# A change to a kernel

A Trainium2 kernel in raw Bass. Each change is traced through the code before it is run; then its result is given, and at the end why.

## The inputs

From the reference program:

~~~python
kernel_name = 'mk_adaln_d1_jaxref_r8_2581e8'
~~~

The reference program's inputs, by name, type and shape:

~~~text
L0_attn_x: float32 [16, 512, 128]
L0_attn_Wq: float32 [128, 128]
L0_attn_bq: float32 [128]
L0_attn_Wk: float32 [128, 128]
L0_attn_bk: float32 [128]
L0_attn_Wv: float32 [128, 128]
L0_attn_bv: float32 [128]
L0_attn_Wo: float32 [128, 128]
L0_attn_bo: float32 [128]
L0_attn_ln_g: float32 [128]
L0_attn_ln_b: float32 [128]
L0_ffn_router_w: float32 [128, 8]
L0_ffn_w_in: float32 [8, 128, 128]
L0_ffn_b_in: float32 [8, 128]
L0_ffn_w_out: float32 [8, 128, 128]
L0_ffn_b_out: float32 [8, 128]
L0_c: float32 [16, 128]
L0_wmod: float32 [128, 768]
~~~

## The kernel

This version passes the check below. Parts that the changes do not touch are left out, as marked.

~~~python
from contextlib import ExitStack
import concourse.bass as bass
from concourse import mybir
F32 = mybir.dt.float32
F32R = mybir.dt.float32r
ALU = mybir.AluOpType
ACT = mybir.ActivationFunctionType
AX = mybir.AxisListType
P = 128
LN_EPS = 1e-5
# ... lines 11 to 22 stand in the diff
    with ExitStack() as ctx:
        def sb(name, shape, dt=F32):
            return ctx.enter_context(nc.sbuf_tensor(name, shape, dt))
        def sem(name):
            return ctx.enter_context(nc.semaphore(name))
# ... lines 28 to 38 left out
        NROW = NE + 3
        rows = sb("rows", [NROW, P])
        cols = sb("cols", [P, NROW])
# ... lines 42 to 50 left out
        win_hi = sb("win_hi", [P, NE, P], F32R)
        win_lo = sb("win_lo", [P, NE, P], F32R)
        wout = sb("wout", [P, NE, P])
# ... lines 54 to 61 stand in the diff
        wmod_sb = sb("wmod_sb", [P, NMOD, P])
        modT = sb("modT", [P, NB, 5])
        gsign_b = sb("gsign_b", [P, NB])
        gabs_b = sb("gabs_b", [P, NB])
        gsign_a = sb("gsign_a", [NB, P])
        gabs_a = sb("gabs_a", [NB, P])
        ga_rows = sb("ga_rows", [NB, 2, P])
        lnb_bc = sb("lnb_bc", [P, NB])
        attn_const = sb("attn_const", [NB, P])
        gates = sb("gates", [P, NB, 2, P])
        x_all = sb("x_all", [P, NB, T, P])
# ... lines 73 to 94 left out
        qT = sb("qT", [P, NTOK])
        v_sb = sb("v_sb", [P, T, P])
# ... lines 97 to 100 left out
        s3 = sb("s3", [P, P])
        outT = sb("outT", [P, NTOK])
        sq = sb("sq", [P, NTOK])
        wog = sb("wog", [P, P])
        ve_o = sb("ve_o", [P, T])
        rstd_o = sb("rstd_o", [P, T])
        st2 = sb("st2", [P, T, 6])
        mv2 = sb("mv2", [P, T, 2])
# ... lines 109 to 115 stand in the diff
        lg = sb("lg", [P, T, NE])
        top = sb("top", [P, T, 8])
        top2 = sb("top2", [P, T, 8])
        lg_cut = sb("lg_cut", [P, T, NE])
        lshift = sb("lshift", [P, T, NE])
        elg = sb("elg", [P, T, NE])
        esum = sb("esum", [P, T])
# ... lines 123 to 170 stand in the diff
        block = ctx.enter_context(nc.Block())
# ... lines 172 to 197 stand in the diff
            pool.memset(top2[:, :, :], 3.0e38).then_inc(s["const_set"], 1)
            pool.wait_ge(s["const_set"], 1)
            pool.affine_select(out=ident[:, :], in_=ident[:, :], compare_op=ALU.not_equal, fill=1.0, base=0,
                               pattern=[[-1, P]], channel_multiplier=1).then_inc(s["const_ready"], 1)
            pool.wait_ge(s["const_set"], 2)
# ... lines 203 to 223 stand in the diff
                pool.tensor_tensor(wog[:, :], wo_gain[:, :], gates[:, n, 0, :], ALU.mult).then_inc(s["wog_ready"], 1)
            def q_norm(n):
                pool.wait_ge(s["qinv_ready"], n + 1)
                pool.tensor_tensor(qn[:, :, :], eq[:, :, :], qinv[:, :].unsqueeze(2).to_broadcast([P, T * HEADS, HEAD_DIM]),
                                   ALU.mult).then_inc(s["qn_ready"], 1)
            def rstd_O(n):
                pool.wait_ge(s["veo_done"], n + 1)
                pool.tensor_tensor(rstd_o[:, :], ve_o[:, :], neg_half[:, :], ALU.pow).then_inc(s["rstdo_ready"], 1)
            def rstd_B(n):
# ... lines 233 to 257 stand in the diff
            la, lb = s["loads_a"], s["loads_b"]
            act.dma_start(c_sb[:, :], c).then_inc(la, DMA)
            act.dma_start(wmod_sb[:, :, :], wmod.rearrange("k (j c) -> k j c", j=NMOD)).then_inc(la, DMA)
            for j, wt in enumerate((Wq, Wv, Wk, Wo)):
                act.dma_start(w_nat[:, j, :], wt).then_inc(la, DMA)
            act.dma_start(rows[0:NE, :], b_in).then_inc(la, DMA)
            for j, r in enumerate((bk, ln_g, ln_b)):
                act.dma_start(rows[NE + j:NE + j + 1, :], r.rearrange("(a n) -> a n", a=1)).then_inc(la, DMA)
            act.dma_start(bo_bc[:, :], bo.rearrange("(a n) -> a n", a=1).to_broadcast([NB, P])).then_inc(la, DMA)
            act.dma_start(bv_mask[:, :], bv.rearrange("(a n) -> a n", a=1).to_broadcast([P, P])).then_inc(la, DMA)
# ... lines 268 to 282 left out
            def h_evac(n):
                act.wait_ge(s["hT_done"], n + 1)
                act.wait_ge(s["modA_ready"], n + 1)
                act.activation(h[:, :], pA[:, :], ACT.Identity, bias=modA[:, 1:2], scale=modA[:, 0:1]).then_inc(s["h_ready"], 1)
                act.activation(h_hi[:, :], pA[:, :], ACT.Identity, bias=modA[:, 1:2], scale=modA[:, 0:1]).then_inc(s["hhi_ready"], 1)
            def h2_evac(n, par):
                act.wait_ge(s["h2T_done"], n + 1)
                act.wait_ge(s["modB_ready"], n + 1)
                act.activation(h2[:, :], pB[:, :], ACT.Identity, bias=modB[:, par, 1:2], scale=modB[:, par, 0:1]).then_inc(s["h2_ready"], 1)
                act.activation(h2_hi[:, par, :], pB[:, :], ACT.Identity, bias=modB[:, par, 1:2], scale=modB[:, par, 0:1]).then_inc(s["h2hi_ready"], 1)
            def exp_k(n):
                act.wait_ge(s["kshift_ready"], n + 1)
                act.activation(ekT[:, :], pA[:, :], ACT.Exp, bias=kshift[:, 0:1], accum_out=ksum[:, :]).then_inc(s["ek_exp"], 1)
            def exp_q(n):
                act.wait_ge(s["qs_ready"], n + 1)
                act.activation(eq[:, :, :], qs[:, :, :], ACT.Exp).then_inc(s["eq_ready"], 1)
# ... lines 299 to 301 left out
            def ek_evac(n):
                act.wait_ge(s["ekT_done"], n + 1)
                act.activation(ek[:, :, :].rearrange("p t c -> p (t c)"), pA[:, :], ACT.Copy).then_inc(s["ek_ready"], 1)
# ... lines 305 to 359 stand in the diff
            mm = pe.matmul
            pe.wait_ge(s["const_ready"], 1)
            pe.wait_ge(s["loads_a"], DMA * LOADS_A)
            for j in range(4):
                pe.transpose(pQT[:, j * P:(j + 1) * P], w_nat[:, j, :], ident[:, :]).then_inc(s["tr_w"], 1)
            pe.transpose(pA[:, 0:NROW], rows[:, :], ident[0:NROW, 0:NROW]).then_inc(s["tr_small"], 1)
            pe.wait_ge(s["silu_ready"], 1)
            pe.transpose(pH[:, 0, 0:NB], silu_c[:, :], ident[0:NB, 0:NB]).then_inc(s["tr_small"], 1)
            pe.wait_ge(s["cols_ready"], 3)
            for i, j in enumerate((1, 0, 4, 3, 5)):
                mm(pB[:, i * NB:(i + 1) * NB], wmod_sb[:, j, :], silu_cT[:, :], start=True, stop=True)
# ... lines 371 to 380 stand in the diff
            def kT(n):
                pe.wait_ge(s["hlo_ready"], n + 1)
                mm(pA[:, :], wk_hi[:, :], h_hi[:, :], start=True, stop=False)
# ... lines 384 to 390 stand in the diff
                    o = pQV[:, t, :, :].rearrange("p a c -> p (a c)")
                    ts = slice(t * P, (t + 1) * P)
                    mm(o, h_hi[:, ts], hi, start=True, stop=False)
                    mm(o, h_hi[:, ts], lo, start=False, stop=False)
                    mm(pQV[:, t, 0, :], bq_ones[:, :], bq_pad[:, :], start=False, stop=False)
                    i = mm(o, h_lo[:, ts], hi, start=False, stop=True)
                i.then_inc(s["qv_done"], 1)
            def ek_back(n):
                pe.wait_ge(s["ek_exp"], n + 1)
                for t in range(T):
                    i = pe.transpose(pA[:, t * P:(t + 1) * P], ekT[:, t * P:(t + 1) * P], ident[:, :])
                i.then_inc(s["ekT_done"], 1)
            def q_turn(n):
                pe.wait_ge(s["v_ready"], n + 1)
                pe.wait_ge(s["qn_ready"], n + 1)
                qf = qn[:, :, :].rearrange("p a d -> p (a d)")
                for t in range(T):
                    i = pe.transpose(pQT[:, t * P:(t + 1) * P], qf[:, t * P:(t + 1) * P], ident[:, :])
                i.then_inc(s["qT_done"], 1)
# ... lines 410 to 424 stand in the diff
            def project(n):
# ... lines 426 to 436 stand in the diff
                i.then_inc(s["h2T_done"], 1)
            def logits(n):
                pe.wait_ge(s["h2hi_ready"], n + 1)
                for t in range(T):
                    i = mm(pB[:, t * NE:(t + 1) * NE], h2[:, t * P:(t + 1) * P], rw[:, :], start=True, stop=True)
# ... lines 442 to 447 stand in the diff
            def hidden(b, par, e):
                if e == 0:
                    pe.wait_ge(s["h2lo_ready"], b + 1)
                w(pe, "gelu_done", NE * b + e - 1)
                o = pH[:, e % 2, :]
# ... lines 453 to 534 stand in the diff
            dve.memset(bq_pad[:, :].bitcast(F32), 0.0)
            dve.memset(bq_ones32[:, :], 0.0)
            dve.memset(bout_hi[:, :].bitcast(F32), 0.0)
            dve.memset(bout_lo[:, :].bitcast(F32), 0.0).then_inc(s["prep_v"], 1)
            dve.wait_ge(s["prep_v"], 1)
            dve.memset(bq_ones32[0:1, :], 1.0)
            dve.memset(bq_ones32[32:33, :], 1.0).then_inc(s["prep_v"], 1)
            dve.wait_ge(s["prep_v"], 2)
            dve.tensor_copy(bq_ones[:, :], bq_ones32[:, :]).then_inc(s["prep_w"], 1)
# ... lines 544 to 552 left out
            dve.tensor_tensor(wk_lo[:, :], pQT[:, 2 * P:3 * P], wk_hi[:, :].bitcast(F32), ALU.subtract).then_inc(s["prep_w"], 1)
            dve.tensor_scalar(wo_gain[:, :], woT[:, :], cols[:, NE + 1:NE + 2], None, ALU.mult).then_inc(s["prep_c"], 1)
# ... lines 555 to 557 left out
                dve.tensor_scalar(modT[:, :, i], pmod[:, i, :], plus, None, ALU.add).then_inc(s["prep_mod"], 1)
            def hold_gate(sign, mag, src, dst, done):
                dve.tensor_scalar(sign, src, 0.0, 2.0, ALU.is_ge, ALU.mult)
                dve.tensor_copy(mag, src).then_inc(s["prep_v"], 1)
                hold_gate.count += 1
                dve.wait_ge(s["prep_v"], hold_gate.count)
                dve.scalar_tensor_tensor(out=mag, in0=mag, scalar=-1.0, in1=src, op0=ALU.mult, op1=ALU.max).then_inc(s["prep_v"], 1)
                hold_gate.count += 1
                dve.wait_ge(s["prep_v"], hold_gate.count)
                dve.tensor_scalar(mag, mag, GATE_MIN, None, ALU.max).then_inc(s["prep_v"], 1)
                hold_gate.count += 1
                dve.wait_ge(s["prep_v"], hold_gate.count)
                dve.scalar_tensor_tensor(out=dst, in0=sign, scalar=-1.0, in1=mag, op0=ALU.add, op1=ALU.mult).then_inc(s[done], 1)
            hold_gate.count = 2
            hold_gate(gsign_b[:, :], gabs_b[:, :], pmod[:, 4, :], modT[:, :, 4], "prep_mod")
            hold_gate(gsign_a[:, :], gabs_a[:, :], pY[0:NB, 0:P], ga_rows[:, 0, :], "rows_ready")
# ... lines 574 to 583 stand in the diff
            dve.tensor_copy(bout_hi[0:2 * NE, :], bout_ld[:, :]).then_inc(s["prep_v"], 1)
            dve.wait_ge(s["prep_v"], hold_gate.count + 1)
            dve.tensor_tensor(bq_pad[32:33, :], bq_ld[32:33, :], bq_tmp[32:33, :].bitcast(F32), ALU.subtract).then_inc(s["prep_w"], 1)
            dve.tensor_tensor(bout_lo[0:2 * NE, :], bout_ld[:, :], bout_hi[0:2 * NE, :].bitcast(F32), ALU.subtract).then_inc(s["prep_w"], 1)
            dve.wait_ge(s["w_hi_ready"], 4)
            dve.tensor_tensor(win_lo[:, :, :], win[:, :, :], win_hi[:, :, :].bitcast(F32), ALU.subtract).then_inc(s["prep_w"], 1)
            dve.wait_ge(s["prep_b"], 1)
            def x_here(n):
                dve.wait_ge(s["x_loaded"], DMA * (n + 1))
            def ln1_stats(n):
                for t in range(T):
                    dve.bn_stats(st1[:, t, :], x_all[:, n, t, :]).then_inc(s["st1_done"], 1)
            def ln1_stats_here(n):
                dve.wait_ge(s["st1_done"], T * n + T)
            def ln1_var(n):
                for t in range(T):
                    dve.bn_aggr(mv1[:, t, :], st1[:, t, :]).then_inc(s["mv1_done"], 1)
                dve.wait_ge(s["mv1_done"], T * n + T)
                dve.tensor_scalar(ve1[:, :], mv1[:, :, 1], LN_EPS, None, ALU.add).then_inc(s["ve1_done"], 1)
            def ln1_apply(n):
                dve.wait_ge(s["rstd1_ready"], n + 1)
                w(dve, "hT_done", n)
                for t in range(T):
                    dve.tensor_scalar(xn1[:, t, :], x_all[:, n, t, :], mv1[:, t, 0:1], rstd1[:, t:t + 1],
                                      ALU.subtract, ALU.mult).then_inc(s["xn1_ready"], 1)
            def h_low(n):
                dve.wait_ge(s["hhi_ready"], n + 1)
                dve.tensor_tensor(h_lo[:, :], h[:, :], h_hi[:, :].bitcast(F32), ALU.subtract).then_inc(s["hlo_ready"], 1)
            def k_max(n):
                dve.wait_ge(s["kT_done"], n + 1)
                dve.tensor_reduce(kmax[:, :], pA[:, :], AX.X, ALU.max).then_inc(s["kmax_done"], 1)
                dve.wait_ge(s["kmax_done"], n + 1)
                dve.tensor_tensor(kbmax[:, :], kmax[:, :], cols[:, NE:NE + 1], ALU.add).then_inc(s["kbmax_done"], 1)
                dve.wait_ge(s["kbmax_done"], n + 1)
                dve.tensor_tensor(kshift[:, :], cols[:, NE:NE + 1], kbmax[:, :], ALU.subtract).then_inc(s["kshift_ready"], 1)
# ... lines 619 to 625 stand in the diff
                                  ALU.subtract).then_inc(s["qs_ready"], 1)
            def q_sum(n):
                dve.wait_ge(s["eq_ready"], n + 1)
                dve.tensor_reduce(qsum[:, :], eq[:, :, :], AX.X, ALU.add).then_inc(s["qsum_done"], 1)
                dve.wait_ge(s["qsum_done"], n + 1)
                dve.reciprocal(qinv[:, :], qsum[:, :]).then_inc(s["qinv_ready"], 1)
            def k_inv(n):
                dve.wait_ge(s["ek_exp"], n + 1)
                dve.reciprocal(kinv[:, :], ksum[:, :]).then_inc(s["kinv_ready"], 1)
            def state_out(n):
# ... lines 636 to 643 left out
                dve.tensor_scalar(smean[:, :], srow[:, :], -1.0 / C, None, ALU.mult).then_inc(s["smean_done"], 1)
                dve.wait_ge(s["smean_done"], n + 1)
                dve.tensor_scalar(s3[:, :], s2[:, :], smean[:, 0:1], None, ALU.add).then_inc(s["s_ready"], 1)
            def out_var(n):
                dve.wait_ge(s["ssq_done"], n + 1)
                dve.tensor_scalar(ve_o[:, :], pSSQ, 1.0 / C, LN_EPS, ALU.mult, ALU.add).then_inc(s["veo_done"], 1)
            def residual1(n):
                dve.wait_ge(s["wo_done"], n + 1)
# ... lines 652 to 658 stand in the diff
            def ln2_stats(n):
                for t in range(T):
                    dve.bn_stats(st2[:, t, :], x_all[:, n, t, :]).then_inc(s["st2_done"], 1)
            def ln2_stats_here(n):
                dve.wait_ge(s["st2_done"], T * n + T)
# ... lines 664 to 668 left out
            def ln2_apply(n):
                dve.wait_ge(s["rstd2_ready"], n + 1)
                w(dve, "h2T_done", n)
                for t in range(T):
                    dve.tensor_scalar(xn2[:, t, :], x_all[:, n, t, :], mv2[:, t, 0:1], rstd2[:, t:t + 1],
                                      ALU.subtract, ALU.mult).then_inc(s["xn2_ready"], 1)
# ... lines 675 to 679 left out
                dve.tensor_copy(lg[:, :, :].rearrange("p t e -> p (t e)"), pB[:, 0:T * NE]).then_inc(s["lg_ready"], 1)
# ... lines 681 to 690 left out
            def gates_out(n):
                dve.wait_ge(s["cut_done"], T * n + T)
                dve.tensor_tensor(chosen[:, :, :], lg[:, :, :], lg_cut[:, :, :], ALU.not_equal).then_inc(s["chosen_done"], 1)
                dve.wait_ge(s["elg_ready"], n + 1)
                dve.tensor_reduce(esum[:, :], elg[:, :, :], AX.X, ALU.add).then_inc(s["esum_done"], 1)
                dve.wait_ge(s["chosen_done"], n + 1)
                dve.tensor_tensor(echosen[:, :, :], elg[:, :, :], chosen[:, :, :], ALU.mult).then_inc(s["echosen_done"], 1)
# ... lines 698 to 779 stand in the diff
        "L0_ffn_b_out", "L0_c", "L0_wmod"]
def kernel(**inputs):
# ... lines 782 to 785 left out
    arrays, args = {}, []
    for name in _INS:
        a = np.ascontiguousarray(inputs[name])
        arrays[f"in_{name}"] = a
        args.append(nc.dram_tensor(f"in_{name}", a.shape, mybir.dt.from_np(a.dtype), kind="ExternalInput").ap())
# ... lines 791 to 796 stand in the diff
~~~

## The check

Each version is built for the chip and then run in the instruction-level simulator with its race detector on. The run must end, and the outputs must be finite and agree with the reference within bounds. A version can fail by a data race, a semaphore race, a deadlock, NaN or inf, wrong values, a read of memory that it has not written, or a refusal by the build. The simulator fills memory that was never written with NaN and refuses most reads of bytes that still belong to an earlier tile.

## Change 1, to the kernel above

~~~diff
--- before.py
+++ after.py
@@ -11,12 +11,15 @@
 GATE_MIN = 0.25
 HEAD_DIM = 8
 DMA = 16
-def adaln_block(nc, x, Wq, bq, Wk, bk, Wv, bv, Wo, bo, ln_g, ln_b, router_w, w_in, b_in, w_out, b_out, c, wmod, out, gate_scratch):
+def adaln_block(nc, x, Wq, bq, Wk, bk, Wv, bv, Wo, bo, ln_g, ln_b, router_w, w_in, b_in, w_out, b_out, c, wmod, out, gate_scratch, route_scratch):
     NB, NTOK, C = x.shape
     T = NTOK // P
     NE = router_w.shape[1]
     HEADS = C // HEAD_DIM
     NMOD = wmod.shape[1] // C
+    ROW = 32
+    U = 4
+    PARTS = 4
     assert C == P and NTOK == 512 and NE == 8 and w_in.shape[2] == P and NMOD == 6
     x_v = x.rearrange("b (p t) c -> b p (t c)", t=T)
     out_v = out.rearrange("b (p t) c -> b p (t c)", t=T)
@@ -54,8 +57,6 @@
         bout_ld = sb("bout_ld", [2 * NE, P])
         bout_hi = sb("bout_hi", [P, P], F32R)
         bout_lo = sb("bout_lo", [P, P], F32R)
-        sel32 = sb("sel32", [P, NE, P])
-        sel = sb("sel", [P, NE, P], F32R)
         c_sb = sb("c_sb", [NB, P])
         silu_c = sb("silu_c", [NB, P])
         silu_cT = sb("silu_cT", [P, NB])
@@ -109,7 +110,8 @@
         ve2 = sb("ve2", [P, T])
         rstd2 = sb("rstd2", [P, T])
         xn2 = sb("xn2", [P, T, P])
-        modB = sb("modB", [P, 2, 3])
+        modB = sb("modB", [P, 2, 2])
+        modG = sb("modG", [P, 2, 1])
         h2 = sb("h2", [P, NTOK])
         h2_hi = sb("h2_hi", [P, 2, NTOK], F32R)
         h2_lo = sb("h2_lo", [P, 2, NTOK], F32R)
@@ -123,48 +125,49 @@
         einv = sb("einv", [P, T])
         chosen = sb("chosen", [P, T, NE])
         echosen = sb("echosen", [P, T, NE])
-        gate = sb("gate", [P, T, NE])
         gate_hi = sb("gate_hi", [P, T, NE], F32R)
         gate2 = sb("gate2", [P, T, P])
         gateT = sb("gateT", [P, 2, NTOK], F32R)
-        u = sb("u", [P, 2, NTOK])
-        v = sb("v", [P, 2, NTOK])
+        gate_rows = sb("gate_rows", [ROW + NE, NTOK])
+        gate_bc = sb("gate_bc", [P, 2, NE, NTOK])
+        u = sb("u", [P, U, NTOK])
+        v = sb("v", [P, U, NTOK])
         yg = sb("yg", [P, NTOK])
         pH = ctx.enter_context(nc.psum_tensor("pH", [P, 2, NTOK], F32))
-        pG = ctx.enter_context(nc.psum_tensor("pG", [P, NTOK], F32))
+        pC = ctx.enter_context(nc.psum_tensor("pC", [P, NTOK], F32))
         pY = ctx.enter_context(nc.psum_tensor("pY", [P, NTOK], F32))
         pB = ctx.enter_context(nc.psum_tensor("pB", [P, NTOK], F32))
         pQV = ctx.enter_context(nc.psum_tensor("pQV", [P, T, 2, P], F32))
         pA = ctx.enter_context(nc.psum_tensor("pA", [P, NTOK], F32))
         pQV_flat = pQV[:, :, :, :].rearrange("p t w c -> p (t w c)")
         pQT = pQV_flat[:, 0:NTOK]
-        pS = pQV_flat[:, NTOK:NTOK + P]
-        pSSQ = pQV_flat[:, NTOK + P:NTOK + P + T]
+        pS = pC[:, 0:P]
+        pSSQ = pB[:, T * NE:T * NE + T]
         q_view = pQV[:, :, 0, :].rearrange("p t (h d) -> p t h d", d=HEAD_DIM)
         s = {n: sem(n) for n in (
             "x_loaded loads_a loads_b const_set const_ready silu_ready tr_w tr_small cols_ready w_hi_ready prep_w mm_mod prep_mod "
-            "mm_const rows_ready gates_stored gates_loaded prep_v prep_b prep_c sel_ready "
+            "mm_const rows_ready gates_stored gates_loaded prep_v prep_b prep_c  "
             "st1_done mv1_done ve1_done rstd1_ready xn1_ready "
             "hT_done modA_ready h_ready hhi_ready hlo_ready kT_done kmax_done kbmax_done kshift_ready ek_exp kinv_ready qv_done qmax_done qs_ready v_ready "
             "eq_ready qsum_done qinv_ready qn_ready ekT_done ek_ready qT_done qT_ready state_done s1_done s2_done smean_done s_ready out_done "
             "outT_ready sq_ready ssq_done veo_done rstdo_ready xg_ready wog_ready wo_done x1_ready st2_done mv2_done ve2_done rstd2_ready xn2_ready "
             "modB_ready h2T_done h2_ready h2hi_ready h2lo_ready logits_done lg_ready top_done top2_done cut_done lshift_ready elg_ready "
             "esum_done einv_done chosen_done echosen_done gate_done ghi_done gate2_ready gateT_done gateT_ready "
-            "mm1_done gelu_done pg_done v_done mm2_done yg_ready yT_done out_ready stored"
+            "gf_ready row_stored part0 part1 part2 part3 modG_ready mm1_done gelu_done v_done mm2_done yg_ready yT_done out_ready stored"
         ).split()}
         def w(eng, name, value):
             if not (isinstance(value, int) and value <= 0):
                 eng.wait_ge(s[name], value)
         LOADS_A = 12
         LOADS_B = 7
-        N_FULL = NB - 3
+        N_FULL = NB - 4
         def run(eng, step):
-            for b in (-3, -2, -1, 0):
+            for b in (-4, -3, -2, -1, 0):
                 step(b, b % 2)
-            with eng.Fori(1, N_FULL - 1, 2) as i:
+            with eng.Fori(1, N_FULL - 2, 2) as i:
                 step(i, 1)
                 step(i + 1, 0)
-            for b in range(N_FULL, NB + 1):
+            for b in range(N_FULL - 1, NB + 1):
                 step(b, b % 2)
         def has(b, stage):
             return not isinstance(b, int) or 0 <= b + stage < NB
@@ -172,26 +175,43 @@
         @block.sync
         def _(sp):
             sp.dma_start(x_all[:, 0, :, :], x_v[0]).then_inc(s["x_loaded"], DMA)
-            for n in (1, 2):
-                sp.wait_ge(s["x_loaded"], DMA * n)
-                sp.dma_start(x_all[:, n, :, :], x_v[n]).then_inc(s["x_loaded"], DMA)
-            sp.wait_ge(s["rows_ready"], 3)
-            sp.dma_start(gate_scratch, ga_rows[:, :, :].rearrange("b w c -> b (w c)")).then_inc(s["gates_stored"], DMA)
-            sp.wait_ge(s["gates_stored"], DMA)
-            sp.dma_start(gates[:, :, :, :].rearrange("p b w c -> p (b w c)"),
-                         gate_scratch.rearrange("(a b) n -> a (b n)", a=1).to_broadcast([P, NB * 2 * P])).then_inc(s["gates_loaded"], DMA)
-            with sp.Fori(3, NB) as i:
-                sp.wait_ge(s["x_loaded"], DMA * i)
-                sp.dma_start(x_all[:, i, :, :], x_v[i]).then_inc(s["x_loaded"], DMA)
-            with sp.Fori(0, NB) as i:
-                sp.wait_ge(s["out_ready"], i + 1)
-                sp.dma_start(out_v[i], x_all[:, i, :, :]).then_inc(s["stored"], DMA)
+            def hold(value):
+                return value if isinstance(value, int) else sp.snap(value)
+            def spread_mod_gates():
+                sp.wait_ge(s["rows_ready"], 3)
+                sp.dma_start(gate_scratch, ga_rows[:, :, :].rearrange("b w c -> b (w c)")).then_inc(s["gates_stored"], DMA)
+                sp.wait_ge(s["gates_stored"], DMA)
+                sp.dma_start(gates[:, :, :, :].rearrange("p b w c -> p (b w c)"),
+                             gate_scratch.rearrange("(a b) n -> a (b n)", a=1).to_broadcast([P, NB * 2 * P])).then_inc(s["gates_loaded"], DMA)
+            def step(b, par):
+                nxt = (par + 1) % 2
+                stored_n, loaded, gates_n = hold(b - 1), hold(b + 5), hold(b + 1)
+                in_flight, out_done, rows_done, left, rows_in = (hold(value) for value in (
+                    DMA * (b + 5), b, b + 2, NE * b, DMA * (b + 2)))
+                if has(b, 5):
+                    sp.wait_ge(s["x_loaded"], in_flight)
+                    sp.dma_start(x_all[:, loaded, :, :], x_v[loaded]).then_inc(s["x_loaded"], DMA)
+                if isinstance(b, int) and b == -3:
+                    spread_mod_gates()
+                if has(b, -1):
+                    sp.wait_ge(s["out_ready"], out_done)
+                    sp.dma_start(out_v[stored_n], x_all[:, stored_n, :, :]).then_inc(s["stored"], DMA)
+                if has(b, 1):
+                    sp.wait_ge(s["gf_ready"], rows_done)
+                    w(sp, "v_done", left)
+                    sp.dma_start(route_scratch[nxt], gate_rows[ROW:ROW + NE, :]).then_inc(s["row_stored"], DMA)
+                    sp.wait_ge(s["row_stored"], rows_in)
+                    for j in range(PARTS):
+                        es = slice(j * NE // PARTS, (j + 1) * NE // PARTS)
+                        sp.dma_start(gate_bc[:, nxt, es, :].rearrange("p e n -> p (e n)"),
+                                     route_scratch[nxt, es, :].rearrange("(a e) n -> a (e n)", a=1).to_broadcast([P, NE // PARTS * NTOK])
+                                     ).then_inc(s[f"part{j}"], DMA)
+            run(sp, step)
             sp.wait_ge(s["stored"], DMA * NB)
         @block.gpsimd
         def _(pool):
             pool.memset(ident[:, :], 0.0).then_inc(s["const_set"], 1)
             pool.memset(blockmask[:, :], 1.0).then_inc(s["const_set"], 1)
-            pool.memset(sel32[:, :, :], 0.0).then_inc(s["const_set"], 1)
             pool.memset(neg_half[:, :], -0.5)
             pool.memset(ones_col[:, :], 1.0)
             pool.memset(gate2[:, :, :], 0.0)
@@ -203,21 +223,20 @@
             bm = blockmask[:, :].rearrange("p (h d) -> p h d", d=HEAD_DIM)
             pool.affine_select(out=bm, in_=bm, compare_op=ALU.is_ge, fill=0.0, base=0,
                                pattern=[[-HEAD_DIM, HEADS], [0, HEAD_DIM]], channel_multiplier=1).then_inc(s["const_set"], 1)
-            pool.wait_ge(s["const_set"], 5)
+            pool.wait_ge(s["const_set"], 4)
             pool.affine_select(out=bm, in_=bm, compare_op=ALU.is_ge, fill=0.0, base=HEAD_DIM - 1,
                                pattern=[[HEAD_DIM, HEADS], [0, HEAD_DIM]], channel_multiplier=-1).then_inc(s["const_ready"], 1)
-            pool.affine_select(out=sel32[:, :, :], in_=sel32[:, :, :], compare_op=ALU.not_equal, fill=1.0, base=0,
-                               pattern=[[-1, NE], [0, P]], channel_multiplier=1).then_inc(s["const_set"], 1)
-            pool.wait_ge(s["const_set"], 6)
-            pool.affine_select(out=sel32[:, :, :], in_=sel32[:, :, :], compare_op=ALU.not_equal, fill=1.0, base=-NE,
-                               pattern=[[-1, NE], [0, P]], channel_multiplier=1).then_inc(s["const_ready"], 1)
             def rstd_L(n):
                 pool.wait_ge(s["ve1_done"], n + 1)
                 pool.tensor_tensor(rstd1[:, :], ve1[:, :], neg_half[:, :], ALU.pow).then_inc(s["rstd1_ready"], 1)
             def mod_A(n):
                 pool.tensor_copy(modA[:, :], modT[:, n, 0:2]).then_inc(s["modA_ready"], 1)
             def mod_B(n, par):
-                pool.tensor_copy(modB[:, par, :], modT[:, n, 2:5]).then_inc(s["modB_ready"], 1)
+                w(pool, "h2hi_ready", n - 1)
+                pool.tensor_copy(modB[:, par, :], modT[:, n, 2:4]).then_inc(s["modB_ready"], 1)
+            def mod_G(b, par):
+                w(pool, "yg_ready", b - 1)
+                pool.tensor_copy(modG[:, par, :], modT[:, b, 4:5]).then_inc(s["modG_ready"], 1)
             def gated_const(n):
                 pool.tensor_tensor(x_all[:, n, :, :], x_all[:, n, :, :],
                                    gates[:, n, 1, :].unsqueeze(1).to_broadcast([P, T, P]), ALU.add).then_inc(s["xg_ready"], 1)
@@ -233,25 +252,29 @@
                 pool.wait_ge(s["ve2_done"], n + 1)
                 pool.tensor_tensor(rstd2[:, :], ve2[:, :], neg_half[:, :], ALU.pow).then_inc(s["rstd2_ready"], 1)
             def step(b, par):
+                if isinstance(b, int) and b == -3:
+                    pool.wait_ge(s["prep_mod"], 5)
                 if isinstance(b, int) and b == -2:
-                    pool.wait_ge(s["prep_mod"], 5)
                     pool.wait_ge(s["gates_loaded"], DMA)
                     pool.wait_ge(s["prep_c"], 1)
-                if has(b, 1) and has(b, 1):
-                    w(pool, "out_ready", b)
+                if has(b, 1):
                     mod_B(b + 1, (par + 1) % 2)
+                if has(b, 0):
+                    mod_G(b, par)
+                if has(b, 3):
+                    w(pool, "hhi_ready", b + 3)
+                    mod_A(b + 3)
                 if has(b, 2):
-                    w(pool, "hhi_ready", b + 2)
-                    mod_A(b + 2)
                     pool.wait_ge(s["xn1_ready"], T * (b + 3))
                     w(pool, "wo_done", b + 2)
                     gated_const(b + 2)
-                    q_norm(b + 2)
+                    rstd_O(b + 2)
                 if has(b, 3):
-                    rstd_L(b + 3)
+                    q_norm(b + 3)
                 if has(b, 2):
-                    rstd_O(b + 2)
                     rstd_B(b + 2)
+                if has(b, 4):
+                    rstd_L(b + 4)
             run(pool, step)
         @block.scalar
         def _(act):
@@ -305,55 +328,62 @@
             def qT_evac(n):
                 act.wait_ge(s["qT_done"], n + 1)
                 act.activation(qT[:, :], pQT, ACT.Copy).then_inc(s["qT_ready"], 1)
+            def v_evac(n):
+                act.wait_ge(s["qs_ready"], n + 1)
+                act.activation(v_sb[:, :, :], pQV[:, :, 1, :], ACT.Copy).then_inc(s["v_ready"], 1)
             def outT_evac(n):
                 act.wait_ge(s["out_done"], n + 1)
-                act.activation(sq[:, :], pA[:, :], ACT.Square).then_inc(s["sq_ready"], 1)
-                act.activation(outT[:, :], pA[:, :], ACT.Copy).then_inc(s["outT_ready"], 1)
+                act.activation(sq[:, :], pC[:, :], ACT.Square).then_inc(s["sq_ready"], 1)
+                act.activation(outT[:, :], pC[:, :], ACT.Copy).then_inc(s["outT_ready"], 1)
             def gateT_evac(n, par):
                 act.wait_ge(s["gateT_done"], n + 1)
+                w(act, "row_stored", DMA * n)
+                act.activation(gate_rows[ROW:ROW + NE, :], pB[ROW:ROW + NE, :], ACT.Copy).then_inc(s["gf_ready"], 1)
                 act.activation(gateT[:, par, :], pB[:, :], ACT.Copy).then_inc(s["gateT_ready"], 1)
             def gelu(b, e):
                 act.wait_ge(s["mm1_done"], NE * b + e + 1)
-                w(act, "v_done", NE * b + e - 1)
-                act.activation(u[:, e % 2, :], pH[:, e % 2, :], ACT.Gelu_apprx_tanh, bias=cols[:, e:e + 1]).then_inc(s["gelu_done"], 1)
+                w(act, "v_done", NE * b + e - U + 1)
+                act.activation(u[:, e % U, :], pH[:, e % 2, :], ACT.Gelu_apprx_tanh, bias=cols[:, e:e + 1]).then_inc(s["gelu_done"], 1)
             def y_gate(b, par):
                 act.wait_ge(s["mm2_done"], NE * (b + 1))
-                act.activation(yg[:, :], pY[:, :], ACT.Copy, scale=modB[:, par, 2:3]).then_inc(s["yg_ready"], 1)
+                act.wait_ge(s["modG_ready"], b + 1)
+                act.activation(yg[:, :], pY[:, :], ACT.Copy, scale=modG[:, par, 0:1]).then_inc(s["yg_ready"], 1)
             def step(b, par):
-                M, B, A = has(b, 0), has(b, 1), has(b, 2)
+                M, B, A2, A1 = has(b, 0), has(b, 1), has(b, 2), has(b, 3)
+                nxt = (par + 1) % 2
+                if M:
+                    gelu(b, 0)
+                if A1:
+                    h_evac(b + 3)
+                if B:
+                    h2_evac(b + 1, nxt)
+                if M:
+                    gelu(b, 1)
                 if has(b, -1):
-                    y_gate(b - 1, (par + 1) % 2)
-                if M:
-                    gelu(b, 0)
-                if A:
-                    h_evac(b + 2)
-                if M:
-                    gelu(b, 1)
-                if B:
-                    h2_evac(b + 1, (par + 1) % 2)
+                    y_gate(b - 1, nxt)
                 if M:
                     gelu(b, 2)
                     gelu(b, 3)
-                if A:
-                    exp_k(b + 2)
-                    exp_q(b + 2)
+                if A2:
+                    outT_evac(b + 2)
                 if B:
                     exp_router(b + 1)
-                if A:
-                    ek_evac(b + 2)
+                if A1:
+                    exp_k(b + 3)
+                    exp_q(b + 3)
+                    v_evac(b + 3)
                 if M:
                     gelu(b, 4)
-                if A:
-                    qT_evac(b + 2)
-                if M:
                     gelu(b, 5)
-                if B:
-                    gateT_evac(b + 1, (par + 1) % 2)
-                if A:
-                    outT_evac(b + 2)
+                if A1:
+                    ek_evac(b + 3)
                 if M:
                     gelu(b, 6)
                     gelu(b, 7)
+                if A1:
+                    qT_evac(b + 3)
+                if B:
+                    gateT_evac(b + 1, nxt)
             run(act, step)
         @block.tensor
         def _(pe):
@@ -371,10 +401,10 @@
             mm(pY[0:NB, 0:P], silu_cT[:, :], wmod_sb[:, 2, :], start=True, stop=True)
             pe.wait_ge(s["w_hi_ready"], 3)
             mm(pY[0:NB, P:2 * P], lnb_bc[:, :], woT[:, :], start=True, stop=True).then_inc(s["mm_mod"], 1)
-            pe.wait_ge(s["prep_w"], 8)
+            pe.wait_ge(s["prep_w"], 7)
             def hT(n):
                 pe.wait_ge(s["xn1_ready"], T * (n + 1))
-                w(pe, "outT_ready", n)
+                w(pe, "ek_ready", n)
                 for t in range(T):
                     i = pe.transpose(pA[:, t * P:(t + 1) * P], xn1[:, t, :], ident[:, :])
                 i.then_inc(s["hT_done"], 1)
@@ -384,7 +414,7 @@
                 mm(pA[:, :], wk_lo[:, :], h_hi[:, :], start=False, stop=False)
                 mm(pA[:, :], wk_hi[:, :], h_lo[:, :], start=False, stop=True).then_inc(s["kT_done"], 1)
             def qv(n):
-                w(pe, "x1_ready", T * n)
+                w(pe, "qT_ready", n)
                 hi = wqv_hi[:, :, :].rearrange("p a c -> p (a c)")
                 lo = wqv_lo[:, :, :].rearrange("p a c -> p (a c)")
                 for t in range(T):
@@ -410,15 +440,18 @@
             def state(n):
                 pe.wait_ge(s["v_ready"], n + 1)
                 pe.wait_ge(s["ek_ready"], n + 1)
+                w(pe, "x1_ready", T * n)
                 for t in range(T):
                     i = mm(pS, ek[:, t, :], v_sb[:, t, :], start=(t == 0), stop=(t == T - 1))
                 i.then_inc(s["state_done"], 1)
             def attend(n):
                 pe.wait_ge(s["s_ready"], n + 1)
                 pe.wait_ge(s["qT_ready"], n + 1)
-                mm(pA[:, :], s3[:, :], qT[:, :], start=True, stop=True).then_inc(s["out_done"], 1)
+                mm(pC[:, :], s3[:, :], qT[:, :], start=True, stop=True).then_inc(s["out_done"], 1)
             def ssq(n):
                 pe.wait_ge(s["sq_ready"], n + 1)
+                w(pe, "lg_ready", n)
+                w(pe, "top_done", T * n)
                 for t in range(T):
                     i = mm(pSSQ[:, t:t + 1], sq[:, t * P:(t + 1) * P], ones_col[:, :], start=True, stop=True)
                 i.then_inc(s["ssq_done"], 1)
@@ -426,11 +459,10 @@
                 pe.wait_ge(s["outT_ready"], n + 1)
                 pe.wait_ge(s["wog_ready"], n + 1)
                 for t in range(T):
-                    i = mm(pQT[:, t * P:(t + 1) * P], outT[:, t * P:(t + 1) * P], wog[:, :], start=True, stop=True)
+                    i = mm(pC[:, t * P:(t + 1) * P], outT[:, t * P:(t + 1) * P], wog[:, :], start=True, stop=True)
                 i.then_inc(s["wo_done"], 1)
             def h2T(n):
                 pe.wait_ge(s["xn2_ready"], T * (n + 1))
-                w(pe, "out_ready", n - 1)
                 w(pe, "gateT_ready", n)
                 for t in range(T):
                     i = pe.transpose(pB[:, t * P:(t + 1) * P], xn2[:, t, :], ident[:, :])
@@ -442,6 +474,8 @@
                 i.then_inc(s["logits_done"], 1)
             def gate_turn(n):
                 pe.wait_ge(s["gate2_ready"], n + 1)
+                w(pe, "out_ready", n - 1)
+                w(pe, "veo_done", n + 2 if not isinstance(n, int) else min(n + 2, NB))
                 for t in range(T):
                     i = pe.transpose(pB[:, t * P:(t + 1) * P], gate2[:, t, :], ident[:, :])
                 i.then_inc(s["gateT_done"], 1)
@@ -453,82 +487,78 @@
                 mm(o, win_hi[:, e, :], h2_hi[:, par, :], start=True, stop=False)
                 mm(o, win_lo[:, e, :], h2_hi[:, par, :], start=False, stop=False)
                 mm(o, win_hi[:, e, :], h2_lo[:, par, :], start=False, stop=True).then_inc(s["mm1_done"], 1)
-            def spread_gate(b, par, e):
+            def combine(b, par, e):
                 if e == 0:
                     pe.wait_ge(s["gateT_ready"], b + 1)
-                w(pe, "v_done", NE * b + e)
-                mm(pG[:, :], sel[:, e, :], gateT[:, par, :], start=True, stop=True).then_inc(s["pg_done"], 1)
-            def combine(b, par, e):
-                if e == 0:
                     w(pe, "yg_ready", b)
                     mm(pY[:, :], bout_hi[:, :], gateT[:, par, :], start=True, stop=False)
                     mm(pY[:, :], bout_lo[:, :], gateT[:, par, :], start=False, stop=False)
                 pe.wait_ge(s["v_done"], NE * b + e + 1)
-                mm(pY[:, :], wout[:, e, :], v[:, e % 2, :], start=False, stop=(e == NE - 1)).then_inc(s["mm2_done"], 1)
+                mm(pY[:, :], wout[:, e, :], v[:, e % U, :], start=False, stop=(e == NE - 1)).then_inc(s["mm2_done"], 1)
             def y_turn(b):
+                clip = (lambda n: n) if not isinstance(b, int) else (lambda n: min(n, NB))
                 pe.wait_ge(s["yg_ready"], b + 1)
-                w(pe, "gateT_ready", b + 2 if not isinstance(b, int) else min(b + 2, NB))
+                w(pe, "lg_ready", clip(b + 3))
+                w(pe, "top_done", T * clip(b + 3))
+                w(pe, "veo_done", clip(b + 4))
                 for t in range(T):
                     i = pe.transpose(pB[:, t * P:(t + 1) * P], yg[:, t * P:(t + 1) * P], ident[:, :])
                 i.then_inc(s["yT_done"], 1)
             def step(b, par):
-                M, B, A = has(b, 0), has(b, 1), has(b, 2)
+                Y, M, B, A2, A1 = has(b, -1), has(b, 0), has(b, 1), has(b, 2), has(b, 3)
                 nxt = (par + 1) % 2
                 if M:
                     hidden(b, par, 0)
-                    spread_gate(b, par, 0)
-                if A:
-                    hT(b + 2)
-                if has(b, -1):
-                    y_turn(b - 1)
-                if M:
-                    hidden(b, par, 1)
-                    combine(b, par, 0)
-                    spread_gate(b, par, 1)
-                if A:
-                    kT(b + 2)
+                if A1:
+                    hT(b + 3)
                 if B:
                     h2T(b + 1)
+                if Y:
+                    combine(b - 1, nxt, 6)
+                if M:
+                    hidden(b, par, 1)
+                if A2:
+                    state(b + 2)
+                if Y:
+                    combine(b - 1, nxt, 7)
                 if M:
                     hidden(b, par, 2)
-                    combine(b, par, 1)
-                    spread_gate(b, par, 2)
-                if A:
-                    qv(b + 2)
                 if B:
                     logits(b + 1)
-                if M:
+                if A1:
+                    kT(b + 3)
+                if M:
+                    combine(b, par, 0)
                     hidden(b, par, 3)
+                if A1:
+                    qv(b + 3)
+                if A2:
+                    attend(b + 2)
+                if M:
+                    combine(b, par, 1)
+                    hidden(b, par, 4)
+                if A2:
+                    ssq(b + 2)
+                    project(b + 2)
+                if M:
                     combine(b, par, 2)
-                    spread_gate(b, par, 3)
-                    hidden(b, par, 4)
+                    hidden(b, par, 5)
+                if Y:
+                    y_turn(b - 1)
+                if M:
                     combine(b, par, 3)
-                    spread_gate(b, par, 4)
-                if A:
-                    ek_back(b + 2)
-                    state(b + 2)
-                if M:
-                    hidden(b, par, 5)
+                    hidden(b, par, 6)
+                if A1:
+                    ek_back(b + 3)
+                if M:
                     combine(b, par, 4)
-                    spread_gate(b, par, 5)
-                if A:
-                    q_turn(b + 2)
+                    hidden(b, par, 7)
+                if A1:
+                    q_turn(b + 3)
                 if B:
                     gate_turn(b + 1)
-                if A:
-                    attend(b + 2)
-                if M:
-                    hidden(b, par, 6)
+                if M:
                     combine(b, par, 5)
-                    spread_gate(b, par, 6)
-                if A:
-                    ssq(b + 2)
-                    project(b + 2)
-                if M:
-                    hidden(b, par, 7)
-                    combine(b, par, 6)
-                    spread_gate(b, par, 7)
-                    combine(b, par, 7)
             run(pe, step)
         @block.vector
         def _(dve):
@@ -574,10 +604,9 @@
             dve.tensor_tensor(attn_const[:, :], pY[0:NB, P:2 * P], bo_bc[:, :], ALU.add).then_inc(s["rows_ready"], 1)
             dve.wait_ge(s["rows_ready"], 2)
             dve.tensor_tensor(ga_rows[:, 1, :], ga_rows[:, 0, :], attn_const[:, :], ALU.mult).then_inc(s["rows_ready"], 1)
-            dve.wait_ge(s["const_ready"], 3)
+            dve.wait_ge(s["const_ready"], 2)
             dve.wait_ge(s["loads_a"], DMA * LOADS_A)
             dve.tensor_tensor(bv_mask[:, :], bv_mask[:, :], blockmask[:, :], ALU.mult).then_inc(s["prep_b"], 1)
-            dve.tensor_copy(sel[:, :, :], sel32[:, :, :]).then_inc(s["prep_w"], 1)
             dve.wait_ge(s["loads_b"], DMA * LOADS_B)
             dve.tensor_copy(bq_pad[0:1, :], bq_ld[0:1, :]).then_inc(s["prep_w"], 1)
             dve.tensor_copy(bq_tmp[32:33, :], bq_ld[32:33, :])
@@ -619,7 +648,6 @@
             def q_shift(n):
                 dve.wait_ge(s["qv_done"], n + 1)
                 dve.tensor_reduce(qmax[:, :].rearrange("p (t h) -> p t h", t=T), q_view, AX.X, ALU.max).then_inc(s["qmax_done"], 1)
-                dve.tensor_copy(v_sb[:, :, :], pQV[:, :, 1, :]).then_inc(s["v_ready"], 1)
                 dve.wait_ge(s["qmax_done"], n + 1)
                 dve.tensor_tensor(qs[:, :, :].rearrange("p (t h) d -> p t h d", t=T), q_view,
                                   qmax[:, :].rearrange("p (t h) -> p t h", t=T).unsqueeze(3).to_broadcast([P, T, HEADS, HEAD_DIM]),
@@ -652,7 +680,7 @@
                 dve.wait_ge(s["rstdo_ready"], n + 1)
                 dve.wait_ge(s["xg_ready"], n + 1)
                 for t in range(T):
-                    dve.scalar_tensor_tensor(out=x_all[:, n, t, :], in0=pQT[:, t * P:(t + 1) * P], scalar=rstd_o[:, t:t + 1],
+                    dve.scalar_tensor_tensor(out=x_all[:, n, t, :], in0=pC[:, t * P:(t + 1) * P], scalar=rstd_o[:, t:t + 1],
                                              in1=x_all[:, n, t, :], op0=ALU.mult, op1=ALU.add).then_inc(s["x1_ready"], 1)
             def x1_here(n):
                 dve.wait_ge(s["x1_ready"], T * n + T)
@@ -698,82 +726,86 @@
                 dve.wait_ge(s["esum_done"], n + 1)
                 dve.reciprocal(einv[:, :], esum[:, :]).then_inc(s["einv_done"], 1)
                 dve.wait_ge(s["einv_done"], n + 1)
-                dve.tensor_tensor(gate[:, :, :], echosen[:, :, :], einv[:, :].unsqueeze(2).to_broadcast([P, T, NE]),
+                w(dve, "gateT_done", n)
+                gate = gate2[:, :, ROW:ROW + NE]
+                dve.tensor_tensor(gate, echosen[:, :, :], einv[:, :].unsqueeze(2).to_broadcast([P, T, NE]),
                                   ALU.mult).then_inc(s["gate_done"], 1)
                 dve.wait_ge(s["gate_done"], n + 1)
-                dve.tensor_copy(gate_hi[:, :, :], gate[:, :, :]).then_inc(s["ghi_done"], 1)
+                dve.tensor_copy(gate_hi[:, :, :], gate).then_inc(s["ghi_done"], 1)
                 dve.wait_ge(s["ghi_done"], n + 1)
-                w(dve, "gateT_done", n)
                 dve.tensor_copy(gate2[:, :, 0:NE], gate_hi[:, :, :].bitcast(F32))
-                dve.tensor_tensor(gate2[:, :, NE:2 * NE], gate[:, :, :], gate_hi[:, :, :].bitcast(F32),
+                dve.tensor_tensor(gate2[:, :, NE:2 * NE], gate, gate_hi[:, :, :].bitcast(F32),
                                   ALU.subtract).then_inc(s["gate2_ready"], 1)
-            def weigh(b, e):
+            def weigh(b, par, e):
                 dve.wait_ge(s["gelu_done"], NE * b + e + 1)
-                dve.wait_ge(s["pg_done"], NE * b + e + 1)
-                w(dve, "mm2_done", NE * b + e - 1)
-                dve.tensor_tensor(v[:, e % 2, :], u[:, e % 2, :], pG[:, :], ALU.mult).then_inc(s["v_done"], 1)
+                dve.wait_ge(s[f"part{e * PARTS // NE}"], DMA * (b + 1))
+                w(dve, "mm2_done", NE * b + e - U + 1)
+                dve.tensor_tensor(v[:, e % U, :], u[:, e % U, :], gate_bc[:, par, e, :], ALU.mult).then_inc(s["v_done"], 1)
             def residual2(b):
                 dve.wait_ge(s["yT_done"], b + 1)
                 xb = x_all[:, b, :, :]
                 dve.tensor_tensor(xb, pB[:, :].rearrange("p (t c) -> p t c", t=T), xb, ALU.add).then_inc(s["out_ready"], 1)
             def step(b, par):
-                M, B, A, L = has(b, 0), has(b, 1), has(b, 2), has(b, 3)
+                Y, M, B, A2, A1, L = has(b, -1), has(b, 0), has(b, 1), has(b, 2), has(b, 3), has(b, 4)
                 nxt = (par + 1) % 2
-                if M:
-                    weigh(b, 0)
-                if B:
-                    ln2_apply(b + 1)
-                if has(b, -1):
-                    residual2(b - 1)
-                if A:
-                    h_low(b + 2)
-                if M:
-                    weigh(b, 1)
+                if Y:
+                    weigh(b - 1, nxt, 7)
+                if A1:
+                    h_low(b + 3)
+                if M:
+                    weigh(b, par, 0)
+                if A2:
+                    state_out(b + 2)
                 if B:
                     h2_low(b + 1, nxt)
-                if A:
-                    k_max(b + 2)
-                if L:
-                    x_here(b + 3)
-                if M:
-                    weigh(b, 2)
-                if A:
-                    q_shift(b + 2)
+                if M:
+                    weigh(b, par, 1)
+                if A1:
+                    k_max(b + 3)
                 if B:
                     route(b + 1)
-                if L:
-                    ln1_stats(b + 3)
-                    ln1_stats_here(b + 3)
-                if M:
-                    weigh(b, 3)
-                if L:
-                    ln1_var(b + 3)
-                if A:
-                    k_inv(b + 2)
-                    q_sum(b + 2)
-                if M:
-                    weigh(b, 4)
+                if M:
+                    weigh(b, par, 2)
+                if A1:
+                    q_shift(b + 3)
+                if A2:
+                    out_var(b + 2)
+                if M:
+                    weigh(b, par, 3)
+                if A2:
+                    residual1(b + 2)
+                    x1_here(b + 2)
+                if A1:
+                    k_inv(b + 3)
+                if A2:
+                    ln2_stats(b + 2)
                 if B:
                     gates_out(b + 1)
-                if A:
-                    state_out(b + 2)
+                if A1:
+                    q_sum(b + 3)
+                if M:
+                    weigh(b, par, 4)
+                if A2:
+                    ln2_stats_here(b + 2)
                 if L:
-                    ln1_apply(b + 3)
-                if M:
-                    weigh(b, 5)
-                if A:
-                    out_var(b + 2)
-                    residual1(b + 2)
-                    x1_here(b + 2)
-                if M:
-                    weigh(b, 6)
-                if A:
-                    ln2_stats(b + 2)
-                    ln2_stats_here(b + 2)
-                if M:
-                    weigh(b, 7)
-                if A:
+                    x_here(b + 4)
+                if Y:
+                    residual2(b - 1)
+                if A2:
                     ln2_var(b + 2)
+                if L:
+                    ln1_stats(b + 4)
+                    ln1_stats_here(b + 4)
+                if M:
+                    weigh(b, par, 5)
+                if L:
+                    ln1_var(b + 4)
+                if A2:
+                    ln2_apply(b + 2)
+                if M:
+                    weigh(b, par, 6)
+                if L:
+                    ln1_apply(b + 4)
             run(dve, step)
 _INS = ["L0_attn_x", "L0_attn_Wq", "L0_attn_bq", "L0_attn_Wk", "L0_attn_bk", "L0_attn_Wv", "L0_attn_bv", "L0_attn_Wo",
         "L0_attn_bo", "L0_attn_ln_g", "L0_attn_ln_b", "L0_ffn_router_w", "L0_ffn_w_in", "L0_ffn_b_in", "L0_ffn_w_out",
@@ -791,6 +823,7 @@
     x_shape = arrays["in_L0_attn_x"].shape
     out = nc.dram_tensor("out", x_shape, F32, kind="ExternalOutput").ap()
     gate_scratch = nc.dram_tensor("gate_scratch", (x_shape[0], 2 * P), F32, kind="Internal").ap()
-    adaln_block(nc, *args, out, gate_scratch)
+    route_scratch = nc.dram_tensor("route_scratch", (2, arrays["in_L0_ffn_router_w"].shape[1], 4 * P), F32, kind="Internal").ap()
+    adaln_block(nc, *args, out, gate_scratch, route_scratch)
     r = run_bass_kernel_spmd(nc, [arrays], core_ids=[0])
     return r.results[0]["out"]
~~~

### Trace

1. Hunks in order.
 - Signature gains `route_scratch`; `ROW`, `U`, `PARTS` are new.
 - `sel32`/`sel` go; `modB` loses a column to the new `modG`.
 - `gate` goes; `gate_rows` and `gate_bc` are new; `u` and `v` get 4 slots.
 - PSUM `pG` becomes `pC`; `pS` moves to pC and `pSSQ` to pB columns 32..35.
 - New semaphores are `gf_ready`, `row_stored`, `part0`..`part3`, `modG_ready`; `pg_done` and `sel_ready` go.
 - `run` starts at -4 and its tail starts at `N_FULL - 1`.
 - SP gets a step function that loads x, stores out and broadcasts routing rows.
 - Pool loses the sel ops; const counts drop; mod_G is added; stages shift to b+3 and b+4.
 - Act gains `v_evac` and a gate_rows copy; its order changes.
 - PE loses `spread_gate`, gains new waits, and combines 6 and 7 move into the next step.
 - DVE weighs from `gate_bc`; its order changes.
 - A DRAM tensor `route_scratch` of [2, 8, 512] is added.

2. Loop cover. For NB = 8, N_FULL = 4 and `Fori(1, 2, 2)` does steps 1 and 2; the tail starts at 3. For larger even NB the last pair is NB-7 and NB-6, and the tail starts at NB-5. In the loop SP loads `b + 5`, at most NB-1, so every stage inside exists. The cover is exact.

3. Counts after the removals. The printed `const_set` increments are ident 1, blockmask 2, top2 3, first bm select 4; `wait_ge(s["const_set"], 4)` matches. `const_ready` reaches 2, and DVE waits 2. `prep_w` loses the sel copy, so 8 becomes 7. These agree.

4. PSUM space: pH 2, pC 1, pY 1, pB 1, pQV 2, pA 1, in all 8 banks, as before. SBUF grows by about 34 KiB, mostly `gate_bc` at 2*8*512*4 = 32 KiB; some buffers are unprinted, so no total can be formed.

5. Do the raw gate rows spoil the bias matmul? `gate2[:, :, 32:40]` now holds the gate, so gateT rows 32..39 are nonzero. `bout_hi` and `bout_lo` were zeroed whole and only rows 0..15 are filled, so those rows add zero. The copy from `pB[ROW:ROW + NE, :]` into `gate_rows` keeps partitions 32..39, legal for Act. The rest of gate2 is memset to 0.

6. Is pB safe between its users? `h2T(n)` waits `gateT_ready` n, and xn2 of block n already depends on ve_o of block n through `rstd_o`, x1 and ln2. `ssq(b+2)` waits `lg_ready` b+2 and `top_done`, so the logits of b+1 have been read. `y_turn(b-1)` waits `veo_done` b+3, so pSSQ of b+2 has been read. `gate_turn(b+1)` waits `out_ready` b, so residual2(b-1) has read the transposed y. All are closed on semaphores.

7. Is pC safe? `state(n)` waits `x1_ready` T*n; attend waits `s_ready`, which follows the reads of pS; project waits `outT_ready`, after both Act reads. `v_evac` waits `qs_ready`, so DVE has left pQV, and `qv` waits `qT_ready`. `v_evac(b+3)` stands after `outT_evac(b+2)` on Act, and out_done implies state(b+2), so v_sb is free. `hT(n)` waits `ek_ready` n. These close.

8. modB, modG. `mod_B(n)` waits `h2hi_ready` n-1, the last reader of that slot; `mod_G(b)` waits `yg_ready` b-1. Both are right. u and v with four slots: `v_done` at NE*b+e-3 and `mm2_done` at NE*b+e-3 cover the previous tenant e-4.

9. Deadlock, a middle step b. Act runs y_gate(b-1) after gelu(b,1) and needs combine(b-1,7), which PE issues before hidden(b,2) and which needs weigh(b-1,7), the first DVE item. DVE route(b+1) needs logits, issued before kT. exp_router follows outT_evac, which needs attend; attend needs state_out, earlier on DVE. gates_out needs exp_router only after residual1, whose project precedes combine(b,2). No cycle shows.

10. SP reuse of `gate_bc` and `route_scratch`. Step b writes slot `nxt`, last read by weigh(b-1, ...). The wait `v_done` NE*b covers all eight, and those weighs waited on the parts of block b-1, so their scratch reads ended too, if each `part` wait is met only by its own DMA. `row_stored` is waited before each read of scratch, and Act waits `row_stored` DMA*n before rewriting gate_rows. The data slots are safe.

11. Is each `part` wait met only by its own DMA? Block b's parts are issued in SP step b-1 and block b+1's in step b, both adding 16 to the same `part{j}`. DVE waits `DMA * (b + 1)`. The Trainium skill (DMA: Bandwidth & Descriptors) states that two DMAs in flight on one semaphore can fill the count with the later one's engine increments, and that completion is not FIFO per issuing engine. So block b's part j must be known complete before SP issues block b+1's.

12. What SP knows at that point: `gf_ready` b+2, `v_done` NE*b, `out_ready` b, and the stored row of b+1. gf_ready comes from gateT_evac(b+1), after `gateT_done` from gate_turn(b+1). PE issues gate_turn(b+1) after combine(b,4), which waited `v_done` NE*b+5, that is weigh(b,4). weigh(b,4) waited part2. So parts 0, 1 and 2 of block b are known landed.

13. part3 is first waited at weigh(b,6), as 6*4//8 = 3. Does anything before gateT_evac(b+1) need weigh(b,6)? gelu(b,7) waits `v_done` NE*b+4, only weigh(b,3). gate_turn(b+1) waits gate2_ready, out_ready b and veo_done b+3, all from DVE items standing before weigh(b,5). combine(b,5) comes after gate_turn and combine(b,6) in the next PE step. So no path runs from part3 of block b to SP's issue of block b+1.

14. First instance, b = 0. SP step -1 issues block 0's part3 (to 16). Step 0 waits gf_ready 2, v_done 0 (skipped), row_stored 32, then issues block 1's part3 (to 32). weigh(0,6) waits part3 >= 16. The two transfers are unordered, so 16 can be made of a mixture. x loads, by contrast, carry `sp.wait_ge(s["x_loaded"], in_flight)` before each issue; the parts carry no such wait.

15. Weighing. Arithmetic, PSUM sharing and slots hold; no hang or value fault was found. The one open place is `part3`, whose consecutive DMAs can be in flight together while weigh(b,6) waits a value that either can help reach. In time the earlier transfer would almost surely have landed, so values would be right, but a race check on ordering should object. The forecast is a semaphore race on `part3`; a pass is possible if the detector takes one queue's transfers as ordered.

Verdict before the run: it fails with a semaphore race (chance of passing: 32 in 100).

### Result

The version failed with a semaphore race.

~~~text
SemaphoreRace: SP (I-80) increments semaphore 194:part3 from 16 to 32 and is not ordered after DVE (I-2613)'s wait for it >= 16, which can be met by SP (I-71) (incremented it to 16) and also by this update: on hardware the wait may pass after either.
~~~

## Trying a fix

Step 13 names the missing path and step 14 this instance: I-71 takes `part3` to 16 for block 0, I-80 takes it to 32 for block 1, and I-2613 is the wait for 16 at `weigh(0, 0, 6)`. SP must wait for `DMA * (b + 1)` before adding block b+1's part.

~~~diff
--- before.py
+++ after.py
@@ -186,5 +186,5 @@
             def step(b, par):
                 nxt = (par + 1) % 2
-                stored_n, loaded, gates_n = hold(b - 1), hold(b + 5), hold(b + 1)
+                stored_n, loaded, parts_in = hold(b - 1), hold(b + 5), hold(DMA * (b + 1))
                 in_flight, out_done, rows_done, left, rows_in = (hold(value) for value in (
                     DMA * (b + 5), b, b + 2, NE * b, DMA * (b + 2)))
@@ -204,4 +204,5 @@
                     for j in range(PARTS):
                         es = slice(j * NE // PARTS, (j + 1) * NE // PARTS)
+                        w(sp, f"part{j}", parts_in)
                         sp.dma_start(gate_bc[:, nxt, es, :].rearrange("p e n -> p (e n)"),
                                      route_scratch[nxt, es, :].rearrange("(a e) n -> a (e n)", a=1).to_broadcast([P, NE // PARTS * NTOK])
~~~

Each part DMA now issues only after all earlier increments of its own semaphore have arrived, so it is ordered after those that DVE counts. At b = -1 the value is 0 and `w` skips it. SP waits only for DMAs it has already issued, so no cycle arises. The held value replaces the unused `gates_n`, so the number of snapped values stays. The main risk is another race that the first report hid, perhaps through left-out lines; steps 6 to 10 make that unlikely. Chance of passing: 86 in 100.

The patched version passed the check.

The run confirms that the waits before the part DMAs clear the report; the patched version was not run on a chip. The patch cures the fault and keeps the change. By step 12 only the wait on `part3` adds order; the other three were not tested alone. It gives up overlap between block b's `part3` transfer and block b+1's. The message does not tie I-2613 to `weigh(0, 0, 6)`: `weigh(0, 0, 7)` also waits for 16.

## Why change 1 failed

A later increment of a counted semaphore is safe if it is ordered after the wait, or after the increments which that wait counted. The quarters of successive blocks had neither order on `part3`; the patch supplies the second. Before the change `weigh` waited `pg_done`, which PE's matmuls raised, so no DMA per block fed that wait. By the Trainium skill (DMA: Bandwidth & Descriptors), two transfers sharing a semaphore can reach 16 on mixed engine increments, so a chip could read a stale `gate_bc`; not run there.

The trace in hindsight. The forecast before the first run was right. Steps 11 to 14 decided it and hold: the shared semaphore, the one quarter without an ordering path, and the first two blocks. The result settles the doubt in step 15 whether one queue's transfers count as ordered: the increments of these two do not. The order in step 9 and the counts in step 3 recount correctly. Step 4 formed no space total, since buffer lines were left out, and the build went through. Step 15's "almost surely have landed" is a guess about timing that no run tested. The patched version passed, so no second fault was hidden from the check.

To carry over. When DMAs for successive blocks increment one semaphore, check for each such semaphore that the wait on the earlier count is passed, or the increments it counts have arrived, before the next DMA is issued; waits on sibling semaphores may cover all but the last one.
